# Gated cross-attention block with shared and top-2 routed expert feed-forward

A Trainium2 kernel in raw Bass, and a series of changes to it. Each change is traced through the code, then its result is given.

Each engine runs its own instruction stream, and counting semaphores order the streams against each other. Per batch element, context and latent rows are normalised, transposed and projected to keys, values and queries, with keys and queries kept as high and low float32r parts, and 16 heads are processed as 8 pairs through shared PSUM banks and the `prob` and `probT` buffers. A gated residual goes into `x1`, after which a softmax router writes the weights of the two best experts to `comb_dram`. Expert 0 runs for all tokens and starts `accT`; experts 1 to E follow in a loop of two per trip, with `cb[0]` and `cb[1]` holding alternate experts' weights while SP loads the next expert's matrices into `raw`. The gpsimd engine first fills `ident`, `neghalf` and the pad columns of `val` and `prob`, counted by `const_set`.

## The inputs

The reference program's inputs, by name, type and shape:

~~~text
x: float32 [16, 112, 256]
ctx_1024: float32 [16, 375, 256]
g_xattn: float32 [1]
g_ffn: float32 [1]
L0_xattn_Wq: float32 [256, 1024]
L0_xattn_Wkv: float32 [256, 2048]
L0_xattn_Wo: float32 [1024, 256]
L0_xattn_ln1_w: float32 [256]
L0_xattn_ln1_b: float32 [256]
L0_xattn_ln2_w: float32 [256]
L0_xattn_ln2_b: float32 [256]
L0_ffn_gate_w: float32 [4, 256]
L0_ffn_eg: float32 [4, 688, 256]
L0_ffn_eu: float32 [4, 688, 256]
L0_ffn_ed: float32 [4, 256, 688]
L0_ffn_sg: float32 [688, 256]
L0_ffn_su: float32 [688, 256]
L0_ffn_sd: float32 [256, 688]
~~~

## The kernel

This version passes the check below. Parts that the changes do not touch are left out, as marked.

~~~python
from contextlib import ExitStack
import concourse.bass as bass
from concourse import mybir
ALU = mybir.AluOpType
ACT = mybir.ActivationFunctionType
AX = mybir.AxisListType
F32 = mybir.dt.float32
F32R = mybir.dt.float32r
EPS = 1e-5
P = 128
DH = 64
KT = 4
CT = 3
PAIRS = 8
GB = 4
def flamingo_block(nc, x, ctx_in, g_xattn, g_ffn, Wq, Wkv, Wo, ln_wb,
                   gate_wT, gateT, upT, downT, out):
    B, L, D = x.shape
    S = ctx_in.shape[1]
    INNER = Wq.shape[1]
    E1, _, I = gateT.shape
    E = E1 - 1
    C = D // P
    SK = S + L
    KW = (SK + KT - 1) // KT * KT
    KR = KW // KT
    SR = S // CT
    H = INNER // DH
    assert H == 2 * PAIRS and S % CT == 0 and KW - SK == 1 and C == 2
    N = B * L
    GT = GB * L
    G = B // GB
    MS = [116] * 4 + [112] * 2
    MO = [sum(MS[:m]) for m in range(6)]
    M6 = len(MS)
    assert sum(MS) == I
    GUW = 2 * C * I
    FW = GUW + M6 * D
    SPLIT = lambda t: t.bitcast(F32)
    with ExitStack() as life:
        def sem(name):
            return life.enter_context(nc.semaphore(name))
        def sb(stack, name, shape, dt=F32):
            return stack.enter_context(nc.sbuf_tensor(name, shape, dt))
# ... lines 45 to 71 left out
        val = sb(one, "val", [P, C, KW])
        kv_h = sb(one, "kv_h", [P, C, KW], F32R)
        kv_l = sb(one, "kv_l", [P, C, KW], F32R)
        xq = sb(one, "xq", [P, C, L])
        k_h = sb(one, "k_h", [P, PAIRS, KW], F32R)
        k_l = sb(one, "k_l", [P, PAIRS, KW], F32R)
        q_h = sb(one, "q_h", [P, PAIRS, L], F32R)
        q_l = sb(one, "q_l", [P, PAIRS, L], F32R)
# ... lines 80 to 82 left out
        rinv = sb(one, "rinv", [L, H])
        prob = sb(one, "prob", [L, 4, KW])
        probT = sb(one, "probT", [KR, 4, KT, L])
        o_h = sb(one, "o_h", [P, PAIRS, L], F32R)
# ... lines 87 to 115 left out
        comb_dram = nc.dram_tensor("comb_dram", (E * B, L), F32, kind="Internal").ap()
        bank = [life.enter_context(nc.psum_tensor(f"bank{i}", [P, 512], F32)) for i in range(8)]
# ... lines 118 to 120 left out
        gb, ub, yb = bank[0:2], bank[4:6], [bank[6], bank[2]]
        x_in, ctx_loaded, small_in, wq_in, out_done = map(sem, (
            "x_in", "ctx_loaded", "small_in", "wq_in", "out_done"))
        wk_in, wv_in, wo_in = map(sem, ("wk_in", "wv_in", "wo_in"))
        wk_hi, wk_lo, wv_hi, wv_lo, wo_hi, wo_lo = map(sem, (
            "wk_hi", "wk_lo", "wv_hi", "wv_lo", "wo_hi", "wo_lo"))
        ident0, const_set, tanh_done = map(sem, ("ident0", "const_set", "tanh_done"))
        stats, aggr, var_eps, rstd_done, lat_done = map(sem, (
            "stats", "aggr", "var_eps", "rstd_done", "lat_done"))
        lstats, laggr, lvar_eps, lrstd_done, rows_done = map(sem, (
            "lstats", "laggr", "lvar_eps", "lrstd_done", "rows_done"))
        kvt_done, val_done, kv_hi_done, kv_lo_done, xq_done = map(sem, (
            "kvt_done", "val_done", "kv_hi_done", "kv_lo_done", "xq_done"))
        kproj, k_hi_done, k_lo_done, vproj, v_out, qproj, q_hi_done, q_lo_done = map(sem, (
            "kproj", "k_hi_done", "k_lo_done", "vproj", "v_out", "qproj", "q_hi_done", "q_lo_done"))
        scored, maxed, exped, inverted, normed, turned, turned_out = map(sem, (
            "scored", "maxed", "exped", "inverted", "normed", "turned", "turned_out"))
        pv_done, o_hi_done, o_lo_done, wo_done, x1_done, fstats, faggr = map(sem, (
            "pv_done", "o_hi_done", "o_lo_done", "wo_done", "x1_done", "fstats", "faggr"))
        fve_done, frstd, xrow_done, xt_done, xn_hi_done, xn_copied, xn_lo_done, gated = map(sem, (
            "fve_done", "frstd", "xrow_done", "xt_done", "xn_hi_done", "xn_copied", "xn_lo_done", "gated"))
        route, route_exp, comb_t, comb_c, comb_out = map(sem, (
            "route", "route_exp", "comb_t", "comb_c", "comb_out"))
        cb_in = [sem(f"cb_in{i}") for i in range(2)]
        ffw_in, ffw_hi, ffw_piece, ffw_lo, gw_in = map(sem, (
            "ffw_in", "ffw_hi", "ffw_piece", "ffw_lo", "gw_in"))
        gate_mm, up_mm, silu_done, h_mul, h_hi_done, h_lo_done, down_mm, y_out, acc_done = map(sem, (
            "gate_mm", "up_mm", "silu_done", "h_mul", "h_hi_done", "h_lo_done", "down_mm", "y_out",
            "acc_done"))
        yt_done, fin, waited = map(sem, ("yt_done", "fin", "waited"))
        S0 = 1
        T0 = 3
        C0 = 1
        V0 = 1
        R0 = 1
        H0 = 1
        ROUTED = 12
        def plain(eng):
            eng.sem_inc(waited, 1)
        block = life.enter_context(nc.Block())
        @block.sync
        def _(sp):
            def load_ctx(t):
                if not isinstance(t, int):
                    sp.wait_ge(lat_done, t)
                elif t > 0:
                    sp.wait_ge(lat_done, t)
                sp.dma_start(ctx_raw[:, :, :],
                             ctx_in[bass.ds(t, 1), :, :].rearrange("a (c p) d -> p (a c) d", p=SR)
                             ).then_inc(ctx_loaded, 16)
            load_ctx(0)
            sp.dma_start(x1[:, :, :], x.rearrange("b l d -> l b d")).then_inc(x_in, 16)
            sp.dma_start(lnw[:, :, :], ln_wb).then_inc(small_in, 16)
            sp.dma_start(gates[:, 0:1], g_xattn.rearrange("(a n) -> a n", a=1).broadcast_to((P, 1))
                         ).then_inc(small_in, 16)
            sp.dma_start(gates[:, 1:2], g_ffn.rearrange("(a n) -> a n", a=1).broadcast_to((P, 1))
                         ).then_inc(small_in, 16)
# ... lines 178 to 186 left out
            sp.dma_start(raw[:, 0:PAIRS * D].rearrange("p (j d) -> p j d", j=PAIRS),
                         Wo.rearrange("(j p) d -> p j d", p=P)).then_inc(wo_in, 16)
            with sp.Fori(2, B) as t:
                load_ctx(t)
            def load_expert(k):
                gate = gateT[k, :, :].rearrange("(c p) i -> p c i", p=P)
                up = upT[k, :, :].rearrange("(c p) i -> p c i", p=P)
                for n, w in enumerate((gate, up)):
                    sp.dma_start(raw[:, n * C * I:(n + 1) * C * I].rearrange("p (c i) -> p c i", c=C),
                                 w).then_inc(ffw_in, 16)
                for m0, m1 in ((0, 4), (4, M6)):
                    sp.dma_start(
                        raw[0:MS[m0], GUW + m0 * D:GUW + m1 * D].rearrange("p (m d) -> p m d", d=D),
                        downT[k, MO[m0]:MO[m0] + (m1 - m0) * MS[m0], :].rearrange(
                            "(m p) d -> p m d", p=MS[m0])).then_inc(ffw_in, 16)
            def load_comb(k):
                sp.dma_start(cb[k % 2][:, :],
                             comb_dram[(k - 1) * B:k * B, :].rearrange("b l -> (b l)")
                             .partition_broadcast(P)).then_inc(cb_in[k % 2], 16)
            sp.wait_ge(wv_lo, C)
            sp.wait_ge(wo_lo, 1)
            load_expert(0)
            sp.wait_ge(x1_done, B)
            sp.dma_start(gw[:, :, :], gate_wT.rearrange("(c p) e -> p c e", p=P)
                         ).then_inc(gw_in, 16)
            sp.wait_ge(ffw_lo, 1)
            load_expert(1)
            sp.wait_ge(comb_c, 1)
            sp.dma_start(comb_dram, combT[:, :]).then_inc(comb_out, 16)
            sp.wait_ge(comb_out, 16)
            load_comb(1)
            load_comb(2)
            for k in range(2, E1):
                sp.wait_ge(ffw_lo, k)
                load_expert(k)
                if k >= 3:
                    sp.wait_ge(y_out, C * G * (k - 1))
                    load_comb(k)
            QB = B // 4
            for q in range(4):
                sp.wait_ge(fin, QB * (q + 1))
                sp.dma_start(out[q * QB:(q + 1) * QB, :, :].rearrange("b l d -> l b d"),
                             x1[:, q * QB:(q + 1) * QB, :]).then_inc(out_done, 16)
            sp.wait_ge(out_done, 64)
        @block.tensor
        def _(pe):
            def three(out_ap, w_hi, w_lo, m_hi, m_lo, start, stop):
                pe.matmul(out_ap, w_hi, m_hi, start=start, stop=False)
                pe.matmul(out_ap, w_hi, m_lo, start=False, stop=False)
                return pe.matmul(out_ap, w_lo, m_hi, start=False, stop=stop)
            def turn_rows(t, c, bank_free):
                pe.wait_ge(rows_done, t + 1)
                for s, at_least in bank_free:
                    pe.wait_ge(s, at_least)
                for r in range(CT + 1):
                    n = SR if r < CT else L
                    mm = pe.transpose(bM[:, r * SR:r * SR + n], rows[0:n, r, c * P:(c + 1) * P],
                                      ident[0:n, 0:n])
                mm.then_inc(kvt_done, 1)
            def project_q(t, half, bank_free):
                pe.wait_ge(xq_done, t + 1)
                for s, at_least in bank_free:
                    pe.wait_ge(s, at_least)
                for i in range(4):
                    j = 4 * half + i
                    for c in range(C):
                        mm = pe.matmul(bM[:, i * L:(i + 1) * L], wq[:, c, j * P:(j + 1) * P],
                                       xq[:, c, :], start=(c == 0), stop=(c == C - 1))
                mm.then_inc(qproj, 1)
            def project_k(t, j):
                if j == 0:
                    pe.wait_ge(kv_lo_done, t + 1)
                    if not (isinstance(t, int) and t == 0):
                        pe.wait_ge(v_out, PAIRS * t)
                else:
                    pe.wait_ge(k_lo_done, PAIRS * t + j)
                for c in range(C):
                    mm = three(bK[:, 0:KW], wkv_h[:, c, j * P:(j + 1) * P],
                               wkv_l[:, c, j * P:(j + 1) * P], kv_h[:, c, :], kv_l[:, c, :],
                               c == 0, c == C - 1)
                mm.then_inc(kproj, 1)
# ... lines 268 to 283 left out
            def scores(b, j):
                pe.wait_ge(k_lo_done, PAIRS * b + j + 1)
                pe.wait_ge(q_lo_done, 2 * b + j // 4 + 1)
                for u in range(2):
                    pe.wait_ge(exped, H * b + 2 * j + u)
                    half = slice(DH * u, DH * (u + 1))
                    three(bS[u][0:L, 0:KW], q_h[half, j, :], q_l[half, j, :],
                          k_h[half, j, :], k_l[half, j, :], True, True).then_inc(scored, 1)
            def turn(b, j):
                for u in range(2):
                    n = H * b + 2 * j + u
                    pe.wait_ge(normed, n + 1)
                    pe.wait_ge(turned_out, n)
                    for s in range(KT):
                        mm = pe.transpose(bT[u][0:KR, s * L:(s + 1) * L],
                                          prob[:, (2 * j + u) % 4, s * KR:(s + 1) * KR],
                                          ident[0:L, 0:L])
                    mm.then_inc(turned, 1)
            def weigh(b, j):
                pe.wait_ge(turned_out, C0 + H * b + 2 * j + 2)
                if j % 2 == 0:
                    pe.wait_ge(v_out, PAIRS * b + j + 2)
                if j % 4 == 0 and not (isinstance(b, int) and b == 0 and j == 0):
                    pe.wait_ge(o_lo_done, 2 * b + j // 4)
                for s in range(KT):
# ... lines 309 to 314 left out
            def project_out(b, bank_free):
                pe.wait_ge(o_lo_done, 2 * b + 2)
                for s, at_least in bank_free:
                    pe.wait_ge(s, at_least)
                for j in range(PAIRS):
                    mm = three(bM[0:L, 0:D], o_h[:, j, :], o_l[:, j, :], wo_h[:, j, :],
                               wo_l[:, j, :], j == 0, j == PAIRS - 1)
                mm.then_inc(wo_done, 1)
            def batch(b, next1, next2):
                for j in range(PAIRS):
                    if j > 0:
                        scores(b, j)
                        turn(b, j - 1)
                    if next1:
                        project_k(b + 1, j)
# ... lines 330 to 332 left out
                        weigh(b, j - 1)
                    if next1 and j == 4:
                        project_q(b + 1, 0, [(x1_done, b)])
                    if next2 and j == 5:
                        turn_rows(b + 2, 0, [(q_lo_done, 2 * b + 3)])
                    if next2 and j == 6:
                        turn_rows(b + 2, 1, [(val_done, 2 * b + 5)])
                if next1:
                    project_q(b + 1, 1, [(val_done, 2 * b + 6)] if next2
                              else [(q_lo_done, 2 * b + 3)])
                turn(b, PAIRS - 1)
                if next1:
                    project_v(b + 1, 3, 0)
                    project_v(b + 1, 3, 1)
                weigh(b, PAIRS - 1)
                if next1:
                    scores(b + 1, 0)
                project_out(b, [(q_lo_done, 2 * b + 4)] if next1 else [(x1_done, b)])
            pe.wait_ge(const_set, 4)
            turn_rows(0, 0, [])
            turn_rows(0, 1, [(val_done, 1)])
            pe.wait_ge(wq_in, 16)
            project_q(0, 0, [(val_done, 2)])
            pe.wait_ge(wk_lo, C)
            for j in range(PAIRS):
                project_k(0, j)
                if j == 0:
                    project_q(0, 1, [(q_lo_done, 1)])
                if j == 1:
                    scores(0, 0)
                if j == 2:
                    turn_rows(1, 0, [(q_lo_done, 2)])
                if j == 3:
                    turn_rows(1, 1, [(val_done, 3)])
            pe.wait_ge(wv_lo, C)
            for i in range(PAIRS // 2):
                project_v(0, i, 0)
                project_v(0, i, 1)
            pe.wait_ge(wo_lo, 1)
            with pe.Fori(0, B - 2) as b:
                batch(b, True, True)
            batch(B - 2, True, False)
            batch(B - 1, False, False)
            def turn_ffn(b, u):
                pe.wait_ge(xrow_done, b + 1)
                pe.wait_ge(xn_lo_done, b)
                for c in range(C):
                    mm = pe.transpose(bT[u][:, c * L:(c + 1) * L], xrow[u][:, c * P:(c + 1) * P],
                                      ident[0:L, 0:L])
                mm.then_inc(xt_done, 1)
            def gate_scores(b, u):
                pe.wait_ge(xn_copied, b + 1)
                for c in range(C):
                    mm = pe.matmul(bM[0:L, bass.ds(b * E, E)], xnT[u][:, c, :], gw[:, c, :],
                                   start=(c == 0), stop=(c == C - 1))
                mm.then_inc(gated, 1)
            pe.wait_ge(gw_in, 16)
            with pe.Fori(0, B // 2) as i:
# ... lines 391 to 393 left out
                gate_scores(2 * i + 1, 1)
            def hidden(k, wt, g, m):
                n = (k * G + g) * M6 + m
                pe.wait_ge(h_mul, n)
                for part, to, done in ((0, gb, gate_mm), (1, ub, up_mm)):
                    for c in range(C):
                        cols = slice((C * part + c) * I + MO[m], (C * part + c) * I + MO[m] + MS[m])
                        tok = bass.ds(g * GT, GT)
                        mm = three(to[m % 2][0:MS[m], 0:GT], w_h[wt][:, cols], w_l[wt][:, cols],
                                   xn_h[:, c, tok], xn_l[:, c, tok], c == 0, c == C - 1)
                    mm.then_inc(done, 1)
            def down(k, wt, g, m):
                n = (k * G + g) * M6 + m
                pe.wait_ge(h_lo_done, H0 + n + 1)
                if m == 0:
                    pe.wait_ge(y_out, C * (k * G + g))
                for c in range(C):
                    cols = slice(GUW + m * D + c * P, GUW + m * D + (c + 1) * P)
                    mm = three(yb[c][:, 0:GT], w_h[wt][0:MS[m], cols], w_l[wt][0:MS[m], cols],
                               h_h[0:MS[m], m, :], h_l[0:MS[m], m, :], m == 0, m == M6 - 1)
                mm.then_inc(down_mm, 1)
            def expert(k, wt):
                pe.wait_ge(ffw_lo, k + 1)
                plain(pe)
                with pe.Fori(0, G) as g:
                    hidden(k, wt, g, 0)
                    hidden(k, wt, g, 1)
                    for m in range(2, M6):
                        if m < M6 - 1:
                            down(k, wt, g, m - 2)
                        hidden(k, wt, g, m)
                    for m in range(M6 - 3, M6):
                        down(k, wt, g, m)
            pe.wait_ge(xn_lo_done, R0 + B)
            expert(0, 0)
            pe.wait_ge(route, ROUTED)
            pe.transpose(bM[0:E * B, 0:L], comb[:, :, :].rearrange("l e b -> l (e b)"),
                         ident[0:L, 0:L]).then_inc(comb_t, 1)
            with pe.Fori(0, E // 2) as i:
                expert(2 * i + 1, 1)
                expert(2 * i + 2, 0)
            pe.wait_ge(acc_done, C * G * E)
            for b in range(B):
                u = b % 2
                if b >= 2:
                    pe.wait_ge(fin, b - 1)
                for c in range(C):
                    mm = pe.transpose(bT[u][0:L, c * P:(c + 1) * P],
                                      accT[:, c, b * L:(b + 1) * L], ident[:, :])
                mm.then_inc(yt_done, 1)
        @block.scalar
        def _(act):
            def split_w(dst, src, loaded, at_least, done):
                act.wait_ge(loaded, at_least)
                act.activation(dst, src, ACT.Copy).then_inc(done, 1)
            def values_in(t, c):
                act.wait_ge(kvt_done, 2 * t + c + 1)
                if not (isinstance(t, int) and t == 0):
                    act.wait_ge(kv_hi_done, t)
                    act.wait_ge(kv_lo_done, t)
                    act.wait_ge(xq_done, t)
                act.activation(val[:, c, 0:S], bM[:, 0:S], ACT.Identity,
                               bias=lnw[:, 1, c:c + 1], scale=lnw[:, 0, c:c + 1])
                act.activation(val[:, c, S:SK], bM[:, S:SK], ACT.Identity,
                               bias=lnw[:, 3, c:c + 1], scale=lnw[:, 2, c:c + 1]
                               ).then_inc(val_done, 1)
            def keys_hi(t, j):
                act.wait_ge(kproj, PAIRS * t + j + 1)
                act.activation(k_h[:, j, :], bK[:, 0:KW], ACT.Copy).then_inc(k_hi_done, 1)
            def values_out(t, i, half):
                act.wait_ge(vproj, PAIRS * t + 2 * i + half + 1)
                if not (isinstance(t, int) and t == 0):
                    act.wait_ge(pv_done, V0 + PAIRS * (t - 1) + 2 * i + 2)
                src = bK if (i, half) == (PAIRS // 2 - 1, 1) else bV
                act.activation(v[:, 2 * half:2 * half + 2, 2 * P * i:2 * P * (i + 1)],
                               src[0:KR, :].rearrange("p (s n) -> p s n", s=2), ACT.Copy
                               ).then_inc(v_out, 1)
            def queries_hi(t, half):
                act.wait_ge(qproj, 2 * t + half + 1)
                act.activation(q_h[:, 4 * half:4 * half + 4, :],
                               bM[:, 0:4 * L].rearrange("p (j l) -> p j l", j=4), ACT.Copy,
                               scale=DH ** -0.5).then_inc(q_hi_done, 1)
            def exps(b, j):
                for u in range(2):
                    h = 2 * j + u
                    act.wait_ge(maxed, H * b + h + 1)
                    act.wait_ge(turned, H * b + h)
                    act.activation(prob[:, h % 4, 0:SK], bS[u][0:L, 0:SK], ACT.Exp,
                                   bias=nmax[:, h:h + 1], accum_out=rsum[:, h:h + 1]
                                   ).then_inc(exped, 1)
            def heads_hi(b, half):
                act.wait_ge(pv_done, V0 + PAIRS * b + 4 * half + 4)
                if not (isinstance(b, int) and b == 0):
                    act.wait_ge(wo_done, b)
                act.activation(o_h[:, 4 * half:4 * half + 4, :],
                               bO[:, 0:4 * L].rearrange("p (j l) -> p j l", j=4), ACT.Copy
                               ).then_inc(o_hi_done, 1)
# ... lines 491 to 494 left out
                    if next1:
                        keys_hi(b + 1, j)
                        if j >= 2:
                            values_out(b + 1, (j - 2) // 2, j % 2)
                        if j == 4:
                            queries_hi(b + 1, 0)
                    if j == 4:
                        heads_hi(b, 0)
                    if next2 and j >= 5 and j < 7:
                        values_in(b + 2, j - 5)
                if next1:
                    queries_hi(b + 1, 1)
                    values_out(b + 1, 3, 0)
                    values_out(b + 1, 3, 1)
                heads_hi(b, 1)
                if next1:
                    exps(b + 1, 0)
            act.wait_ge(small_in, 48)
            act.wait_ge(const_set, 4)
            act.activation(tgate[:, :], gates[:, :], ACT.Tanh).then_inc(tanh_done, 1)
            for c in range(C):
                split_w(wkv_h[:, c, 0:INNER], raw[:, c * INNER:(c + 1) * INNER],
                        wk_in, 16 * C, wk_hi)
            values_in(0, 0)
            values_in(0, 1)
            for c in range(C):
                split_w(wkv_h[:, c, INNER:2 * INNER], raw[:, (C + c) * INNER:(C + c + 1) * INNER],
                        wv_in, 16 * C, wv_hi)
            queries_hi(0, 0)
            for j in range(PAIRS):
                keys_hi(0, j)
                if j == 0:
                    queries_hi(0, 1)
                if j == 1:
                    exps(0, 0)
                if j == 2:
                    values_in(1, 0)
# ... lines 532 to 538 left out
            with act.Fori(0, B - 2) as b:
                batch(b, True, True)
            batch(B - 2, True, False)
            batch(B - 1, False, False)
            act.wait_ge(x1_done, B)
            act.wait_ge(ffw_in, 64)
# ... lines 545 to 549 left out
            with act.Fori(0, B // 2) as i:
                for u in range(2):
# ... lines 552 to 557 left out
                    act.activation(xnT[u][:, :, :], src, ACT.Copy).then_inc(xn_copied, 1)
            act.wait_ge(route, 2)
            act.activation(ex[:, :, :], lg[:, :, :], ACT.Exp).then_inc(route_exp, 1)
            def expert(k, wt, shared, more):
                with act.Fori(0, G) as g:
                    for m in range(M6):
                        n = (k * G + g) * M6 + m
                        act.wait_ge(gate_mm, n + 1)
                        act.wait_ge(h_mul, n)
                        act.activation(sl[0:MS[m], m % 2, :], gb[m % 2][0:MS[m], 0:GT], ACT.Silu
                                       ).then_inc(silu_done, 1)
                        if more and m in (2, 3):
                            if m == 2:
                                act.wait_ge(ffw_in, 64 * (k + 2))
                                act.wait_ge(down_mm, M6 * G * k)
                                act.activation(w_h[1 - wt][:, bass.ds(g * I, I)],
                                               raw[:, bass.ds(g * I, I)], ACT.Copy)
                            else:
                                cols = bass.ds(g * D + GUW, D)
                                act.activation(w_h[1 - wt][0:MS[0], cols], raw[0:MS[0], cols],
                                               ACT.Copy).then_inc(ffw_piece, 1)
                    if shared:
                        act.wait_ge(down_mm, (k * G + g + 1) * M6)
                        for c in range(C):
                            act.activation(accT[:, c, bass.ds(g * GT, GT)], yb[c][:, 0:GT],
                                           ACT.Copy).then_inc(y_out, 1)
                if more:
                    act.activation(w_h[1 - wt][0:MS[4], GUW + 4 * D:FW],
                                   raw[0:MS[4], GUW + 4 * D:FW], ACT.Copy).then_inc(ffw_hi, 1)
# ... lines 587 to 592 left out
        def _(dve):
            TILES = [(SR, r) for r in range(CT)] + [(L, CT)]
# ... lines 595 to 627 left out
            def latent_norm(t):
                dve.wait_ge(lrstd_done, t + 1)
                dve.tensor_scalar(rows[0:L, CT, :], rows[0:L, CT, :], lmv[:, 0:1], lrstd[:, 0:1],
                                  ALU.subtract, ALU.mult).then_inc(rows_done, 1)
            def split_lo(dst, full, hi, waits, done):
                for s, at_least in waits:
                    dve.wait_ge(s, at_least)
                dve.tensor_tensor(dst, full, SPLIT(hi), ALU.subtract).then_inc(done, 1)
            def values_in_hi(t):
                dve.wait_ge(val_done, 2 * t + 2)
                if not (isinstance(t, int) and t == 0):
                    dve.wait_ge(vproj, PAIRS * t)
                dve.tensor_copy(kv_h[:, :, :], val[:, :, :]).then_inc(kv_hi_done, 1)
            def keys_lo(t, j):
                split_lo(k_l[:, j, :], bK[:, 0:KW], k_h[:, j, :],
                         [(k_hi_done, PAIRS * t + j + 1)], k_lo_done)
            def queries_lo(t, half):
                dve.wait_ge(q_hi_done, 2 * t + half + 1)
                js = slice(4 * half, 4 * half + 4)
                dve.scalar_tensor_tensor(q_l[:, js, :],
                                         bM[:, 0:4 * L].rearrange("p (j l) -> p j l", j=4),
                                         DH ** -0.5, SPLIT(q_h[:, js, :]), ALU.mult, ALU.subtract
                                         ).then_inc(q_lo_done, 1)
            def maxima(b, j):
                for u in range(2):
                    h = 2 * j + u
                    dve.wait_ge(scored, H * b + h + 1)
                    dve.tensor_reduce(nmax[:, h:h + 1], bS[u][0:L, 0:SK], AX.X, ALU.max,
                                      negate=True).then_inc(maxed, 1)
            def invert(b, h):
                dve.wait_ge(exped, S0 + H * b + h + 1)
                dve.reciprocal(rinv[:, h:h + 1], rsum[:, h:h + 1]).then_inc(inverted, 1)
            def turned_copy(b, h):
                dve.wait_ge(turned, T0 + H * b + h + 1)
                dve.wait_ge(pv_done, PAIRS * b + h // 2)
                dve.tensor_copy(probT[:, h % 4, :, :],
                                bT[h % 2][0:KR, 0:KT * L].rearrange("p (s l) -> p s l", s=KT)
                                ).then_inc(turned_out, 1)
            def heads_lo(b, half):
                js = slice(4 * half, 4 * half + 4)
                split_lo(o_l[:, js, :], bO[:, 0:4 * L].rearrange("p (j l) -> p j l", j=4),
                         o_h[:, js, :], [(o_hi_done, 2 * b + half + 1)], o_lo_done)
            def residual(b):
                dve.wait_ge(wo_done, b + 1)
                xb = x1[:, bass.ds(b, 1), :].rearrange("p a d -> p (a d)")
                dve.scalar_tensor_tensor(xb, bM[0:L, 0:D], tgate[0:L, 0:1], xb,
                                         ALU.mult, ALU.add).then_inc(x1_done, 1)
                dve.wait_ge(x1_done, b + 1)
                dve.bn_stats(ffn_st[:, bass.ds(b, 1), :].rearrange("p a s -> p (a s)"), xb
                             ).then_inc(fstats, 1)
# ... lines 678 to 732 left out
            with dve.Fori(0, B - 2) as b:
                batch(b, True, True)
            batch(B - 2, True, False)
            batch(B - 1, False, False)
            dve.wait_ge(fstats, B)
            for b in range(B):
# ... lines 739 to 759 left out
            def routed(i):
                i.then_inc(route, 1)
                step[0] += 1
                dve.wait_ge(route, step[0])
            def over_e(ap):
                return ap.unsqueeze(2).broadcast_to((L, B, E))
# ... lines 766 to 768 left out
            routed(dve.tensor_tensor(lg[:, :, :], bM[0:L, 0:B * E].rearrange("p (b e) -> p b e", e=E),
                                     over_e(lmax[:, :]), ALU.subtract))
            dve.wait_ge(route_exp, 1)
            routed(dve.tensor_reduce(esum[:, :], ex[:, :, :], AX.X, ALU.add))
            routed(dve.reciprocal(wsum[:, :], esum[:, :]))
            routed(dve.tensor_tensor(sc[:, :, :], ex[:, :, :], over_e(wsum[:, :]), ALU.mult))
            for f in range(E):
                fs = lambda n: sc[:, :, f:f + 1].broadcast_to((L, B, n))
                i = dve.tensor_tensor(beat[:, f, :, 0:f + 1], fs(f + 1), sc[:, :, 0:f + 1],
                                      ALU.is_gt)
                if f < E - 1:
                    i = dve.tensor_tensor(beat[:, f, :, f + 1:E], fs(E - 1 - f),
                                          sc[:, :, f + 1:E], ALU.is_ge)
            routed(i)
            routed(dve.tensor_reduce(rank[:, :, :], beat[:, :, :, :].rearrange("p f b e -> p b e f"),
                                     AX.X, ALU.add))
            routed(dve.scalar_tensor_tensor(wsel[:, :, :], rank[:, :, :], 1.5, sc[:, :, :],
                                            ALU.is_lt, ALU.mult))
            routed(dve.tensor_reduce(esum[:, :], wsel[:, :, :], AX.X, ALU.add))
            routed(dve.tensor_scalar(esum[:, :], esum[:, :], 1e-20, None, ALU.add))
            routed(dve.reciprocal(wsum[:, :], esum[:, :]))
            routed(dve.tensor_tensor(comb[:, :, :].rearrange("p e b -> p b e"), wsel[:, :, :],
                                     over_e(wsum[:, :]), ALU.mult))
            assert step[0] == ROUTED
            def expert(k, wt, turn):
                shared = isinstance(k, int)
                if not shared:
                    dve.wait_ge(cb_in[wt], 16 * turn)
                    plain(dve)
                with dve.Fori(0, G) as g:
                    for m in range(M6):
                        n = (k * G + g) * M6 + m
                        dve.wait_ge(silu_done, n + 1)
                        dve.wait_ge(up_mm, n + 1)
                        dve.wait_ge(h_lo_done, n)
                        dve.tensor_tensor(hf[0:MS[m], m % 2, :], ub[m % 2][0:MS[m], 0:GT],
                                          sl[0:MS[m], m % 2, :], ALU.mult).then_inc(h_mul, 1)
                        dve.wait_ge(h_mul, H0 + n + 1)
                        dve.wait_ge(down_mm, M6 * (k * G + g))
                        dve.tensor_copy(h_h[0:MS[m], m, :], hf[0:MS[m], m % 2, :]
                                        ).then_inc(h_hi_done, 1)
                    if not shared:
                        dve.wait_ge(down_mm, (k * G + g + 1) * M6)
                        dve.wait_ge(acc_done, C * ((k - 1) * G + g))
                        for c in range(C):
                            dve.tensor_tensor(ytmp[:, c, :], yb[c][:, 0:GT],
                                              cb[wt][:, bass.ds(g * GT, GT)], ALU.mult
                                              ).then_inc(y_out, 1)
            expert(0, 0, 0)
            dve.wait_ge(comb_t, 1)
            dve.tensor_copy(combT[:, :], bM[0:E * B, 0:L]).then_inc(comb_c, 1)
            with dve.Fori(0, E // 2) as i:
                expert(2 * i + 1, 1, i + 1)
                expert(2 * i + 2, 0, i + 1)
            with dve.Fori(0, B // 2) as i:
                for u in range(2):
                    b = 2 * i + u
                    dve.wait_ge(yt_done, b + 1)
                    xb = x1[:, bass.ds(b, 1), :].rearrange("p a d -> p (a d)")
                    dve.scalar_tensor_tensor(xb, bT[u][0:L, 0:D], tgate[0:L, 1:2], xb,
                                             ALU.mult, ALU.add).then_inc(fin, 1)
        @block.gpsimd
        def _(pool):
            pool.memset(ident[:, :], 0.0).then_inc(ident0, 1)
            pool.memset(neghalf[:, :], -0.5).then_inc(const_set, 1)
            pool.memset(val[:, :, SK:KW], 0.0).then_inc(const_set, 1)
            pool.memset(prob[:, :, SK:KW], 0.0).then_inc(const_set, 1)
            pool.wait_ge(ident0, 1)
            pool.affine_select(out=ident[:, :], in_=ident[:, :], compare_op=ALU.not_equal,
                               fill=1.0, base=0, pattern=[[-1, P]], channel_multiplier=1
                               ).then_inc(const_set, 1)
            for s, start in ((exped, S0), (turned, T0), (turned_out, C0), (pv_done, V0),
                             (xt_done, R0), (xn_lo_done, R0), (h_mul, H0), (h_lo_done, H0)):
                pool.sem_inc(s, start)
            pool.wait_ge(const_set, 4)
            def power(dst, src, cols):
                return pool.tensor_tensor(dst, src, cols, ALU.pow)
            def row_rstd(t):
                pool.wait_ge(var_eps, t + 1)
                power(rstd[:, 0:CT], ve[:, 0:CT], neghalf[0:SR, 0:CT])
                power(rstd[0:L, CT:CT + 1], ve[0:L, CT:CT + 1], neghalf[0:L, 0:1]
                      ).then_inc(rstd_done, 1)
            def latent_rstd(t):
                pool.wait_ge(lvar_eps, t + 1)
                power(lrstd[:, :], lve[:, :], neghalf[0:L, 0:1]).then_inc(lrstd_done, 1)
            def normalise(b, j):
                for u in range(2):
                    h = 2 * j + u
                    pool.wait_ge(inverted, H * b + h + 1)
                    plain(pool)
                    pool.tensor_scalar(prob[:, h % 4, 0:SK], prob[:, h % 4, 0:SK],
                                       rinv[:, h:h + 1], None, ALU.mult).then_inc(normed, 1)
            def queries_in(t):
                pool.wait_ge(val_done, 2 * t + 2)
                if not (isinstance(t, int) and t == 0):
                    pool.wait_ge(qproj, 2 * t)
                    plain(pool)
                pool.tensor_copy(xq[:, :, :], val[:, :, S:SK]).then_inc(xq_done, 1)
            def values_in_lo(t):
                pool.wait_ge(kv_hi_done, t + 1)
                pool.tensor_tensor(kv_l[:, :, :], val[:, :, :], SPLIT(kv_h[:, :, :]),
                                   ALU.subtract).then_inc(kv_lo_done, 1)
            def batch(b, next1, next2):
# ... lines 872 to 901 left out
            with pool.Fori(0, B - 2) as b:
                batch(b, True, True)
            batch(B - 2, True, False)
            batch(B - 1, False, False)
            pool.wait_ge(fve_done, 1)
            power(ffn_rstd[:, :], ffn_ve[:, :], neghalf[0:L, :]).then_inc(frstd, 1)
            pool.wait_ge(ffw_hi, 1)
            def lo_part(wt, n, cols):
                return pool.tensor_tensor(w_l[wt][0:n, cols], raw[0:n, cols],
                                          SPLIT(w_h[wt][0:n, cols]), ALU.subtract)
            lo_part(0, P, slice(0, GUW))
            lo_part(0, MS[0], slice(GUW, GUW + 4 * D))
            lo_part(0, MS[4], slice(GUW + 4 * D, FW)).then_inc(ffw_lo, 1)
            def expert(k, wt, shared, more):
                with pool.Fori(0, G) as g:
                    for m in range(M6):
                        n = (k * G + g) * M6 + m
                        pool.wait_ge(h_hi_done, n + 1)
                        pool.tensor_tensor(h_l[0:MS[m], m, :], hf[0:MS[m], m % 2, :],
                                           SPLIT(h_h[0:MS[m], m, :]), ALU.subtract
                                           ).then_inc(h_lo_done, 1)
                        if more and m == 3:
                            pool.wait_ge(ffw_piece, k * G + g + 1)
                            lo_part(1 - wt, P, bass.ds(g * I, I))
                            lo_part(1 - wt, MS[0], bass.ds(g * D + GUW, D))
                    if not shared:
                        for c in range(C):
                            acc = accT[:, c, bass.ds(g * GT, GT)]
                            pool.wait_ge(y_out, C * (k * G + g) + c + 1)
                            pool.tensor_tensor(acc, acc, ytmp[:, c, :], ALU.add
                                               ).then_inc(acc_done, 1)
                if more:
                    pool.wait_ge(ffw_hi, k + 2)
                    lo_part(1 - wt, MS[4], slice(GUW + 4 * D, FW)).then_inc(ffw_lo, 1)
            expert(0, 0, True, True)
            expert(1, 1, False, True)
# ... lines 938 to 940 left out
def kernel(x, ctx_1024, g_xattn, g_ffn, L0_xattn_Wq, L0_xattn_Wkv, L0_xattn_Wo, L0_xattn_ln1_w,
# ... lines 942 to 945 left out
    from concourse.bass_utils import run_bass_kernel_spmd
    def experts(shared, routed):
        both = np.concatenate([np.asarray(shared)[None], np.asarray(routed)])
        return both.transpose(0, 2, 1)
# ... lines 950 to 959 left out
    for name, a in ins:
        a = np.ascontiguousarray(a)
        arrays[f"in_{name}"] = a
        aps.append(nc.dram_tensor(f"in_{name}", a.shape, mybir.dt.from_np(a.dtype),
                                  kind="ExternalInput").ap())
    shape = np.asarray(x).shape
    out = nc.dram_tensor("out_x", shape, F32, kind="ExternalOutput").ap()
# ... lines 967 to 970 left out
~~~

## The check

Each version is built for the chip and then run in the instruction-level simulator with its race detector on. The run must end, and the outputs must be finite and agree with the reference within bounds. A version can fail by a data race (a PSUM bank conflict among them), a semaphore race, a deadlock, NaN or inf, wrong values, a read of memory that it has not written, or a refusal by the build. The simulator fills memory that was never written with NaN and refuses most reads of bytes that still belong to an earlier tile.

## Change 1, to the kernel above

~~~diff
--- before.py
+++ after.py
@@ -818,8 +818,8 @@
             dve.wait_ge(comb_t, 1)
             dve.tensor_copy(combT[:, :], bM[0:E * B, 0:L]).then_inc(comb_c, 1)
             with dve.Fori(0, E // 2) as i:
-                expert(2 * i + 1, 1, i + 1)
-                expert(2 * i + 2, 0, i + 1)
+                expert(2 * i + 1, 1, False)
+                expert(2 * i + 2, 0, False)
             with dve.Fori(0, B // 2) as i:
                 for u in range(2):
                     b = 2 * i + u
~~~

The two looped `expert` calls on the vector engine now pass `False`, where they passed `i + 1`, as the parameter `turn`. Two things are to be checked: whether `shared = isinstance(k, int)` still tells the looped calls from `expert(0, 0, 0)`, and whether `dve.wait_ge(cb_in[wt], 16 * turn)` holds each read of `cb[wt]` until that expert's `load_comb` has landed.

`expert(0, 0, 0)` gets a Python int as `k`. In the loop, `i` comes from `dve.Fori(0, E // 2)`, so `2 * i + 1` and `2 * i + 2` are register expressions. `isinstance(k, int)` therefore still separates them, and the looped calls still multiply by `cb[wt]`.

`16 * False` is 0, so the wait passes at a semaphore's starting value and asks for no load. Before the last expert another path exists: the scalar engine's `act.wait_ge(ffw_in, 64 * (k + 2))` covers `load_expert(k + 1)`, issued after `load_comb(k)` on all 16 DMA engines. The Trainium skill (DMA: Bandwidth & Descriptors) says an increment lands after every earlier write of its engine, and `silu_done` carries that on.

Expert E lacks that path. `range(2, E1)` ends at E, so no expert load follows `load_comb(E)`, which fills `cb[0]` because E is even. It is issued once `y_out` reaches `C * G * (E - 1)`, when the multiplies of expert E - 2 are done. The multiply into `ytmp` then reads `cb[0]` with nothing ordering it after that write: a data race.

Verdict: it fails with a data race.

Result: the version failed with a data race.

~~~text
RaceCondition: Single-core race (core 0)
READ(cb0) without proper synchronization with prior op WRITE(cb0) that updates cb_in0 to 32, but this READ only waited on cb_in0 >= 16. The prior op is SDMA packets on HWDGE queue of SP (qSPDynamicHW) engines 0,1,2,3,4,5,6,7,8,9,10,11,12,13,14,15 (#51 on engine 0).
Prior Instruction I-115 :  SP DMACopy wait:S[y_out]>=24 out=[dt.float32@cb0_set:[[1792, 128], [1, 1792]]] in=[dt.float32@comb_dram_set+5376:[[0, 128], [1, 1792]]] queue=qSPDynamicHW mode=Copy oob_is_err=True cce_op=AluOpType.bypass single_packet=False ant_dge_precooked=True  update:S[cb_in0]+=16
Current Instruction I-4058 : DVE TensorTensor out=[dt.float32@ytmp_set:[[896, 128], [1, 448]]] in=[dt.float32@bank6_set:[[512, 128], [1, 448]], dt.float32@cb0_set:R[DVE_tmp_4063][[1792, 128], [1, 448]]] op=AluOpType.mult  update:S[y_out]++1
~~~

## Change 2, to the kernel above

~~~diff
--- before.py
+++ after.py
@@ -510,7 +510,7 @@
                 if next1:
                     exps(b + 1, 0)
             act.wait_ge(small_in, 48)
-            act.wait_ge(const_set, 4)
+            act.wait_ge(const_set, 1)
             act.activation(tgate[:, :], gates[:, :], ACT.Tanh).then_inc(tanh_done, 1)
             for c in range(C):
                 split_w(wkv_h[:, c, 0:INNER], raw[:, c * INNER:(c + 1) * INNER],
~~~

The scalar engine's opening wait on `const_set` now asks for 1 instead of 4. Two things are to be checked: whether everything the scalar engine touches from its `Tanh` on is ordered after any gpsimd memset it depends on, and whether the read of `val[:, :, SK:KW]` in `values_in_hi` is ordered after its memset through `val_done` and `kvt_done`.

The `Tanh` reads `gates`, covered by `act.wait_ge(small_in, 48)` for three loads of 16, and writes `tgate`. The printed `split_w` calls read `raw` under `wk_in` and `wv_in` and write `wkv_h`. None of these buffers is filled by gpsimd. `values_in(0, 0)` waits for `kvt_done` at 1, writes `val` only in columns `0:S` and `S:SK`, and reads `bM` and `lnw`. `exps` writes `prob` only in `0:SK`. In the printed lines the scalar engine never touches the one pad column (`KW - SK == 1`) of `val` or `prob`, and it uses neither `neghalf` nor `ident`.

`values_in_hi(0)` reads all of `val` after `val_done` reaches 2. Those two increments come from `values_in(0, 0)` and `values_in(0, 1)`, which wait for `kvt_done` at 1 and 2. The tensor engine raises `kvt_done` in `turn_rows`, behind its own `pe.wait_ge(const_set, 4)`. A count of 4 needs all four gpsimd increments, the one of `pool.memset(val[:, :, SK:KW], 0.0)` among them. The pad is filled before the vector engine reads it, without any help from the scalar engine's opening wait.

Verdict: it passes the check.

Result: the version passed the check.

## Change 3, to the kernel above

~~~diff
--- before.py
+++ after.py
@@ -348,7 +348,7 @@
                 if next1:
                     scores(b + 1, 0)
                 project_out(b, [(q_lo_done, 2 * b + 4)] if next1 else [(x1_done, b)])
-            pe.wait_ge(const_set, 4)
+            pe.wait_ge(const_set, 1)
             turn_rows(0, 0, [])
             turn_rows(0, 1, [(val_done, 1)])
             pe.wait_ge(wq_in, 16)
~~~

The tensor engine's opening wait on `const_set` now asks for 1 instead of 4. Two things are to be checked: whether the first read of `ident` in `turn_rows(0, 0, [])` is ordered after the `affine_select` through `rows_done` and `rstd_done`, and whether later reads of the pad columns `SK:KW` of `val` and `prob` are ordered after their memsets.

`turn_rows(0, 0, [])` starts with `pe.wait_ge(rows_done, t + 1)`, here 1, and only then transposes with `ident[0:n, 0:n]`. `latent_norm(0)` raises `rows_done` after `dve.wait_ge(lrstd_done, t + 1)`. Both `rstd_done` and `lrstd_done` are raised by `power` instructions that gpsimd issues behind `pool.wait_ge(const_set, 4)`. Reaching 4 needs the increment of the `affine_select`, so `ident` is complete before the first normalised row exists, and the tensor engine reads nothing between its opening wait and `rows_done`. Later uses of `ident` follow this one in its stream.

The pad of `val` is read by `values_in_hi` after `val_done`, which the scalar engine raises behind its own `act.wait_ge(const_set, 4)`, and by `values_in_lo` on gpsimd, behind gpsimd's wait for 4. The pad of `prob` is read in `turn`, whose four slices of `KR` columns reach up to `KW`. That read waits for `normed` at `n + 1`, raised by `normalise` on gpsimd, also behind the wait for 4. Both memsets are among the four counted instructions, so each pad is filled before it is read.

Verdict: it passes the check.

Result: the version passed the check.

## Change 4, on top of change 3

~~~diff
--- before.py
+++ after.py
@@ -139,9 +139,8 @@
             "pv_done", "o_hi_done", "o_lo_done", "wo_done", "x1_done", "fstats", "faggr"))
         fve_done, frstd, xrow_done, xt_done, xn_hi_done, xn_copied, xn_lo_done, gated = map(sem, (
             "fve_done", "frstd", "xrow_done", "xt_done", "xn_hi_done", "xn_copied", "xn_lo_done", "gated"))
-        route, route_exp, comb_t, comb_c, comb_out = map(sem, (
-            "route", "route_exp", "comb_t", "comb_c", "comb_out"))
-        cb_in = [sem(f"cb_in{i}") for i in range(2)]
+        route, route_exp, comb_t, comb_c, comb_out, cb_in = map(sem, (
+            "route", "route_exp", "comb_t", "comb_c", "comb_out", "cb_in"))
         ffw_in, ffw_hi, ffw_piece, ffw_lo, gw_in = map(sem, (
             "ffw_in", "ffw_hi", "ffw_piece", "ffw_lo", "gw_in"))
         gate_mm, up_mm, silu_done, h_mul, h_hi_done, h_lo_done, down_mm, y_out, acc_done = map(sem, (
@@ -202,7 +201,7 @@
             def load_comb(k):
                 sp.dma_start(cb[k % 2][:, :],
                              comb_dram[(k - 1) * B:k * B, :].rearrange("b l -> (b l)")
-                             .partition_broadcast(P)).then_inc(cb_in[k % 2], 16)
+                             .partition_broadcast(P)).then_inc(cb_in, 16)
             sp.wait_ge(wv_lo, C)
             sp.wait_ge(wo_lo, 1)
             load_expert(0)
@@ -510,7 +509,7 @@
                 if next1:
                     exps(b + 1, 0)
             act.wait_ge(small_in, 48)
-            act.wait_ge(const_set, 4)
+            act.wait_ge(const_set, 1)
             act.activation(tgate[:, :], gates[:, :], ACT.Tanh).then_inc(tanh_done, 1)
             for c in range(C):
                 split_w(wkv_h[:, c, 0:INNER], raw[:, c * INNER:(c + 1) * INNER],
@@ -790,10 +789,9 @@
             routed(dve.tensor_tensor(comb[:, :, :].rearrange("p e b -> p b e"), wsel[:, :, :],
                                      over_e(wsum[:, :]), ALU.mult))
             assert step[0] == ROUTED
-            def expert(k, wt, turn):
-                shared = isinstance(k, int)
+            def expert(k, wt, shared):
                 if not shared:
-                    dve.wait_ge(cb_in[wt], 16 * turn)
+                    dve.wait_ge(cb_in, 16 * k)
                     plain(dve)
                 with dve.Fori(0, G) as g:
                     for m in range(M6):
@@ -814,12 +812,12 @@
                             dve.tensor_tensor(ytmp[:, c, :], yb[c][:, 0:GT],
                                               cb[wt][:, bass.ds(g * GT, GT)], ALU.mult
                                               ).then_inc(y_out, 1)
-            expert(0, 0, 0)
+            expert(0, 0, True)
             dve.wait_ge(comb_t, 1)
             dve.tensor_copy(combT[:, :], bM[0:E * B, 0:L]).then_inc(comb_c, 1)
             with dve.Fori(0, E // 2) as i:
-                expert(2 * i + 1, 1, i + 1)
-                expert(2 * i + 2, 0, i + 1)
+                expert(2 * i + 1, 1, False)
+                expert(2 * i + 2, 0, False)
             with dve.Fori(0, B // 2) as i:
                 for u in range(2):
                     b = 2 * i + u
@@ -830,9 +828,9 @@
         @block.gpsimd
         def _(pool):
             pool.memset(ident[:, :], 0.0).then_inc(ident0, 1)
-            pool.memset(neghalf[:, :], -0.5).then_inc(const_set, 1)
-            pool.memset(val[:, :, SK:KW], 0.0).then_inc(const_set, 1)
-            pool.memset(prob[:, :, SK:KW], 0.0).then_inc(const_set, 1)
+            pool.memset(neghalf[:, :], -0.5)
+            pool.memset(val[:, :, SK:KW], 0.0)
+            pool.memset(prob[:, :, SK:KW], 0.0)
             pool.wait_ge(ident0, 1)
             pool.affine_select(out=ident[:, :], in_=ident[:, :], compare_op=ALU.not_equal,
                                fill=1.0, base=0, pattern=[[-1, P]], channel_multiplier=1
@@ -840,7 +838,6 @@
             for s, start in ((exped, S0), (turned, T0), (turned_out, C0), (pv_done, V0),
                              (xt_done, R0), (xn_lo_done, R0), (h_mul, H0), (h_lo_done, H0)):
                 pool.sem_inc(s, start)
-            pool.wait_ge(const_set, 4)
             def power(dst, src, cols):
                 return pool.tensor_tensor(dst, src, cols, ALU.pow)
             def row_rstd(t):
~~~

The two `cb_in` semaphores become one, awaited at `16 * k`, three gpsimd memsets lose their `const_set` increments, gpsimd's own wait goes, and the scalar engine waits for 1. Two things are to be checked: whether `cb_in` at `16 * k` proves that expert `k`'s `load_comb` has landed, and whether every read of `neghalf` and the `val` and `prob` pads is ordered after its memset.

SP issues `load_comb(1)` and `load_comb(2)` with no wait between them, and both now add single steps from 16 DMA engines to one `cb_in`. For expert 1 the vector engine waits for 16. The Trainium skill (DMA: Bandwidth & Descriptors) states that a later DMA's early increments can fill such a count, so 16 alone does not prove that `load_comb(1)` has landed. This weakness lies in the expert phase, after all of attention.

The break comes earlier, in the first row normalisation. `pool.memset(neghalf[:, :], -0.5)` no longer increments anything. Gpsimd's remaining printed waits before `row_rstd(0)` reads `neghalf[0:SR, 0:CT]` are `ident0` at 1, raised by the memset in front of that one, and `var_eps` at 1, which says that `ve` is ready. Neither proves that `neghalf` was written, and issue order on the engine is no proof for the check, so this read is a data race. On a chip each Q7 core would read partitions it filled itself, so no core depends on another for this read.

Verdict: it fails with a data race.

Result: the version failed with a data race.

~~~text
RaceCondition: Single-core race (core 0)
READ(neghalf) without proper synchronization with prior op WRITE(neghalf) which is Pool instruction #6, but this READ is only synchronized with Pool instructions through #5.
Prior Instruction I-4102 :  PL Memset out=[dt.float32@neghalf_set:[[16, 128], [1, 16]]] mode=Const constant=3204448256 
Current Instruction I-4118 :  PL TensorTensor wait:S[var_eps]>=1 out=[dt.float32@rstd_set:[[4, 125], [1, 3]]] in=[dt.float32@ve_set:[[4, 125], [1, 3]], dt.float32@neghalf_set:[[16, 125], [1, 3]]] op=AluOpType.pow 
~~~

## Change 5, to the kernel above

~~~diff
--- before.py
+++ after.py
@@ -840,7 +840,6 @@
             for s, start in ((exped, S0), (turned, T0), (turned_out, C0), (pv_done, V0),
                              (xt_done, R0), (xn_lo_done, R0), (h_mul, H0), (h_lo_done, H0)):
                 pool.sem_inc(s, start)
-            pool.wait_ge(const_set, 4)
             def power(dst, src, cols):
                 return pool.tensor_tensor(dst, src, cols, ALU.pow)
             def row_rstd(t):
~~~

The gpsimd engine no longer waits for `const_set` to reach 4 before its main work. Two things are to be checked: whether the reads of `neghalf` by `power` in `row_rstd` and `latent_rstd` are ordered after the memset that fills it, and whether the read of `val[:, :, SK:KW]` in `values_in_lo` is ordered after its memset through `kv_hi_done`.

`neghalf` is written by `pool.memset(neghalf[:, :], -0.5)`, which raises `const_set`. `row_rstd(0)` reads it: `power` takes `neghalf[0:SR, 0:CT]` on the same engine. Between the two, the printed lines of gpsimd wait for `ident0` at 1 and `var_eps` at 1. The memset of `ident`, issued just before that of `neghalf`, raises `ident0`, so that count says nothing of the later one. `var_eps` says that `ve` is ready, not `neghalf`. Gpsimd now reads no `const_set` value before this point, so only program order stands between write and read, and the check reports a data race.

`values_in_lo` waits for `kv_hi_done`, raised after `val_done` at 2, which the scalar engine raises behind its own wait for 4; the pad of `val` is ordered.

On a chip a stale read between cores would not arise here: by the Trainium skill (GPSIMD Engine Reference), Q7 core k serves partitions 16k to 16k+15 of each instruction, so each core reads what it wrote itself.

Verdict: it fails with a data race.

Result: the version failed with a data race.

~~~text
RaceCondition: Single-core race (core 0)
READ(neghalf) without proper synchronization with prior op WRITE(neghalf) which is Pool instruction #6, but this READ is only synchronized with Pool instructions through #5.
Prior Instruction I-4106 :  PL Memset out=[dt.float32@neghalf_set:[[16, 128], [1, 16]]] mode=Const constant=3204448256  update:S[const_set]++1
Current Instruction I-4122 :  PL TensorTensor wait:S[var_eps]>=1 out=[dt.float32@rstd_set:[[4, 125], [1, 3]]] in=[dt.float32@ve_set:[[4, 125], [1, 3]], dt.float32@neghalf_set:[[16, 125], [1, 3]]] op=AluOpType.pow 
~~~
